# A change to a kernel

A Trainium2 kernel in raw Bass. Each change is traced through the code before it is run; then its result is given, and at the end why.

## The inputs

From the reference program:

~~~python
kernel_name = 'mk_gps_d2_gnn_r16_c5dbf4'
~~~

The reference program's inputs, by name, type and shape:

~~~text
x: float32 [625, 512]
src: int32 [20625]
dst: int32 [20625]
edge_attr_20: float32 [20625, 20]
edge_attr_4: float32 [20625, 4]
edge_weight: float32 [20625]
L0_gnn_W_l: float32 [512, 512]
L0_gnn_W_r: float32 [512, 512]
L0_gnn_b: float32 [512]
L0_mix_W_qkv: float32 [1536, 512]
L0_mix_W_proj: float32 [512, 512]
L0_mix_b_proj: float32 [512]
L0_ffn_r_w1: float32 [512, 128]
L0_ffn_r_b1: float32 [128]
L0_ffn_r_w2: float32 [128, 3]
L0_ffn_r_b2: float32 [3]
L0_ffn_wq0: float32 [512, 512]
L0_ffn_wk0: float32 [512, 512]
L0_ffn_wv0: float32 [512, 512]
L0_ffn_wo0: float32 [512, 512]
L0_ffn_wq1: float32 [512, 512]
L0_ffn_wk1: float32 [512, 256]
L0_ffn_wv1: float32 [512, 256]
L0_ffn_wo1: float32 [512, 512]
L0_ffn_wq2: float32 [512, 512]
L0_ffn_wk2: float32 [512, 64]
L0_ffn_wv2: float32 [512, 64]
L0_ffn_wo2: float32 [512, 512]
L1_gnn_w_in2f_s: float32 [128, 32]
L1_gnn_w_in2f_v: float32 [128, 32]
L1_gnn_W1: float32 [20, 32]
L1_gnn_b1: float32 [32]
L1_gnn_W2: float32 [32, 192]
L1_gnn_b2: float32 [192]
L1_gnn_w_f2o1_s: float32 [64, 128]
L1_gnn_w_f2o1_v: float32 [64, 128]
L1_gnn_w_f2o2_s: float32 [128, 128]
L1_gnn_w_f2o2_v: float32 [128, 128]
L1_mix_Wq: float32 [512, 512]
L1_mix_bq: float32 [512]
L1_mix_Wk: float32 [512, 512]
L1_mix_bk: float32 [512]
L1_mix_Wv: float32 [512, 512]
L1_mix_bv: float32 [512]
L1_mix_Wp: float32 [512, 512]
L1_mix_bp: float32 [512]
L1_ffn_positions: float32 [128, 512]
L1_ffn_scales: float32 [128]
L1_ffn_value_weight: float32 [128, 512, 512]
L1_ffn_out_W: float32 [512, 512]
L1_ffn_out_b: float32 [512]
~~~

## The kernel

This version passes the check below. Parts that the changes do not touch are left out, as marked.

~~~python
import concourse.bass as bass
import concourse.mybir as mybir
from contextlib import ExitStack
F32 = mybir.dt.float32
F32R = mybir.dt.float32r
BF16 = mybir.dt.bfloat16
F16 = mybir.dt.float16
I32 = mybir.dt.int32
ALU = mybir.AluOpType
ACT = mybir.ActivationFunctionType
AX = mybir.AxisListType
N = 625
D = 512
P = 125
T = N // P
K = D // 128
NT = 628
HN = NT // 2
E = 20625
ET = E // P
CH = 15
NCH = ET // CH
COUNT_CHUNKS = 2
COUNTS = -(-NCH // COUNT_CHUNKS)
COUNT_BANKS = 6
F_FIRST = 1
HALF = 313
FIELD = 4096.0
ROUND = 1.5 * 2.0 ** 35
CENTRE = FIELD / 2 - 1
GROUPS = 3
GT = 56
FT = 4
FSTEPS = GT // FT
FPAIRS = FSTEPS // 2
HALVES = 2 * FSTEPS
ROW_PARTS = (slice(0, 112), slice(112, P))
LANDED = 16 * len(ROW_PARTS)
F_CONSTS = 16 * 4 * GROUPS + 2 * LANDED
EDGE_STEPS = 7
HOT_S = 3
R = 20
F = 32
EB = 5
NB = CH // EB
HOT_V = EB - HOT_S
RING = 5
IS3 = 3.0 ** -0.5
ANCHORS = 128
DUOS = ANCHORS // 2
OPERANDS = 7
B11, T1, T2, B22, T3, B21, T4 = range(OPERANDS)
GROUPS_AFTER = (3, 6, 8, 11, 13, 16, 18)
DUO_GROUPS = 18
DUO_READS = 17
HEADS = 8
DH = D // HEADS
PAIRS = HEADS // 2
EPS = 1e-5
VW = 2 * DH + 2
TILES = [(0, 1), (2, 3), (4,)]
CONTEXT = [("num", 0)]
# ... lines 63 to 65 left out
CONTEXT_AND_ROWS = CONTEXT[:-1] + [("proj", 0)] + CONTEXT[-1:] + [("proj", 1), ("proj", 2)]
UNITS = [(s, i) for s, n in (
# ... lines 68 to 70 left out
LAG = 2
UNITS += [("mean", 0), ("hidden", 0), ("logits", 0)] + [(s, i) for s, n in (("xt1", T), ("q1", K), ("k1", K), ("v1", 3)) for i in range(n)]
ITEMS = HEADS * T
def attention_steps(i):
    done = i - LAG
    return (i if i < ITEMS else None, done // T - 1 if done > 0 and done % T == 0 else None,
            done if 0 <= done < ITEMS else None)
ATTENTION = []
# ... lines 79 to 89 left out
BY_SCALAR = {"score", "ov1"}
SPLIT = {"xt0", "xwl", "q0", "k0", "v0", "kv0", "ct0", "xt1", "q1", "k1", "v1", "probT", "attn",
         "xt2", "k2", "v2", "qT2", "kv2", "ct2", "xt3", "outT"}
WEIGHTS = [("L0_gnn_W_l", ("xwl", 2)), ("L0_q", ("q0", K - 1)), ("L0_gnn_W_r", ("xwr", 2)),
           ("L0_k", ("k0", 2)), ("L0_v", ("v0", 2)), ("L0_proj", ("proj0", 2)),
           ("F_q", ("q1", K - 1)), ("F_k", ("k1", K - 1)), ("F_v", ("v1", 2)), ("F_o", ("proj1", 2)),
           ("L1_q", ("q2", 2)), ("L1_k", ("k2", 2)), ("L1_v", ("v2", 2)), ("L1_p", ("proj2", 2)),
           ("out_W", ("final", 2))]
NUMBER = {u: n for n, u in enumerate(UNITS)}
WEIGHT = {n: i for i, (n, _) in enumerate(WEIGHTS)}
SIDE = (0, 0, 1, 0, 1, 0, 0, 1, 0, 1, 0, 1, 0, 1, 0)
LOADS = [SIDE[:w + 1].count(SIDE[w]) for w in range(len(WEIGHTS))]
SHARER = [max((e for e in range(w) if SIDE[e] == SIDE[w]), default=None) for w in range(len(WEIGHTS))]
BESIDE_FILTERS = [("xwl", t) for t in range(T)] + [("deg", t) for t in range(T)] + [("agg", t) for t in range(T)]
HALVES_AFTER = (2, 4, 6, 9, 11, 12, 13, 14, 15, 16, 19, 22, 25, 28, 28)
SLOT = {u: n % 4 for n, u in enumerate(UNITS)}
for n in range(NUMBER[("xwl", 0)], NUMBER[("agg", 2)] + 1):
    SLOT[UNITS[n]] = 3 - (n - NUMBER[("xwl", 0)]) % 2
SLOT_USER = {u: max((e for e in range(n) if SLOT[UNITS[e]] == SLOT[u]), default=None) for n, u in enumerate(UNITS)}
def unit_ending(stage, t):
    if stage == "deg":
        return ("deg", 0) if t == T - 1 else None
    for m, tiles in enumerate(TILES):
        if t == tiles[-1]:
            return stage, m
    return None
def halves_beside(n):
    return range(HALVES_AFTER[n - 1] if n else 0, HALVES_AFTER[n])
def steps_freed(n):
    return [h // 2 + 2 for h in halves_beside(n) if h % 2 and h // 2 + 2 < FSTEPS]
def drains(unit):
    mine = unit[0] in BY_SCALAR
    return sum((u[0] in BY_SCALAR) == mine for u in UNITS[:NUMBER[unit] + 1])
def splits(unit):
    return sum(u[0] in SPLIT for u in UNITS[:NUMBER[unit] + 1])
def count_end(m):
    return min(COUNT_CHUNKS * (m + 1), NCH) - 1
def count_bank(n):
    return n % COUNT_BANKS
def tile_columns(t):
    return slice(t * P, (t + 1) * P)
def halves(buf):
    return buf.rearrange("p (h n) -> p h n", h=2)
def build(nc, A, out):
    with ExitStack() as ctx:
        def sb(name, shape, dt, scope=ctx):
            return scope.enter_context(nc.sbuf_tensor(name, shape, dt))
        def sem(name):
            return ctx.enter_context(nc.semaphore(name))
        X = sb("X", [P, T, D], F32)
        with ExitStack() as s:
            keys_low_a = sb("keys_low_a", [128, HEADS // 2, NT], F32R, s)
        XN = sb("XN", [P, T, D], F32)
# ... lines 143 to 157 left out
            hTh = sb("hTh", [GROUPS * F + 1, 2, FT * P], F32R, s)
        with ExitStack() as s:
            RAW = sb("RAW", [128, 2, 2, K, D], F32, s)
            TS = sb("TS", [128, 4, 2, D], F32, s)
        with ExitStack() as s:
            sb("below_gat", [128, 3, K, D], F32, s)
            gatW = sb("gatW", [P, 3, CH, 128], F32, s)
        Wraw, Wh, Wl = ([None, None] for _ in range(3))
        for i in (1, 0):
            Wraw[i], Wh[i], Wl[i] = sb(f"Wraw{i}", [128, K, D], F32), sb(f"Wh{i}", [128, K, D], F32R), sb(f"Wl{i}", [128, K, D], F32R)
        rows = sb("rows", [P, 4, D], F32)
        ident = sb("ident", [128, 128], F32)
        ones = sb("ones", [128, 64], F32)
        onesr = sb("onesr", [128, 64], F32R)
        stats = sb("stats", [P, T, 6], F32)
        meanvar = sb("meanvar", [P, T, 2], F32)
        rstd = sb("rstd", [P, T], F32)
        rdeg = sb("rdeg", [P, T], F32)
        rden = sb("rden", [P, T, HEADS], F32)
# ... lines 177 to 195 left out
        srcF = sb("srcF", [P, ET], F32)
        dstI = sb("dstI", [P, ET], I32)
        iota16 = sb("iota16", [P, NT], F16)
        PS = ctx.enter_context(nc.psum_tensor("PS", [128, 8, 512], F32))
        with ExitStack() as area:
            with ExitStack() as s:
                hotS = sb("hotS", [P, 2, CH, N + 1], BF16, s)
                hotD = sb("hotD", [P, 2, CH, HALF + 1], BF16, s)
                dstMod = sb("dstMod", [P, ET], F32, s)
                dstWeight = sb("dstWeight", [P, ET], F32, s)
# ... lines 206 to 211 left out
                AT = sb("AT", [P, T, 2, HALF], F32, s)
# ... lines 213 to 224 left out
                XWl = sb("XWl", [P, T, D], F32R, s)
                sb("above_XW", [P, 2 * T * PAIRS * (VW - 2 * DH)], F32, s)
                QTh = sb("QTh", [128, K, NT], F32R, s)
                QTl = sb("QTl", [128, K, NT], F32R, s)
                sig = sb("sig", [P, T, D], F32, s)
                full = sb("full", [128, 3, 1024], F32, s)
                KVh = sb("KVh", [128, PAIRS, VW], F32R, s)
                KVl = sb("KVl", [128, PAIRS, VW], F32R, s)
        with ExitStack() as s:
            KEh = sb("KEh", [P, T, D], F32R, s)
            KEl = sb("KEl", [P, T, D], F32R, s)
        with ExitStack() as s:
            OTh = sb("OTh", [128, K, NT], F32R, s)
            OTl = sb("OTl", [128, K, NT], F32R, s)
        with ExitStack() as s:
            queries_both = sb("queries_both", [128, HEADS, NT], F32R, s)
            keys_high = sb("keys_high", [128, HEADS, NT], F32R, s)
            VFh = sb("VFh", [P, T, D], F32R, s)
            VFl = sb("VFl", [P, T, D], F32R, s)
# ... lines 244 to 247 left out
        with ExitStack() as s:
# ... lines 249 to 252 left out
            QS = sb("QS", [P, T, D], F32, s)
# ... lines 254 to 279 left out
        with ExitStack() as late:
# ... lines 281 to 288 left out
            XF = sb("XF", [128, K, 4 * P], F32, late)
            SF = sb("SF", [128, 4, 2, 2 * P], F32, late)
# ... lines 291 to 305 left out
        filters = nc.dram_tensor("filters", (P, GROUPS * GT, 128), F32, kind="Internal").ap()
        nodes = nc.dram_tensor("nodes", (N, 128), F32, kind="Internal").ap()
# ... lines 308 to 314 left out
        consts_ready = sem("consts_ready")
        vector_step = sem("vector_step")
        filled = sem("filled")
        drained_v = sem("drained_v")
        drained_s = sem("drained_s")
        value_ready = sem("value_ready")
        upper_ready = sem("upper_ready")
        var_ready = sem("var_ready")
        std_ready = sem("std_ready")
        xn_ready = sem("xn_ready")
        ids_ready = sem("ids_ready")
        hot_ready = sem("hot_ready")
        counted = sem("counted")
        copied = sem("copied")
        added = sem("added")
        at_upper = sem("at_upper")
        at_ready = sem("at_ready")
        at_final = sem("at_final")
        raised = sem("raised")
        lowered = sem("lowered")
        sig_ready = sem("sig_ready")
        x_bias = sem("x_bias")
# ... lines 337 to 410 left out
        def slot(unit):
            return PS[:, 2 * SLOT[unit]:2 * SLOT[unit] + 2, :]
        def score_row(unit):
            return slot(unit)[0:P].rearrange("p b n -> p (b n)")[:, 512 - HN:512 - HN + NT]
        def keys_low(head):
            return (keys_low_a if head < HEADS // 2 else keys_low_b)[:, head % (HEADS // 2)]
        def name_of(w):
            return WEIGHTS[w][0]
        def for_chunks(eng, body):
            body(0, 0, 0)
            with eng.Fori(0, (NCH - 3) // 2) as i:
                body(2 * i + 1, 1, i)
                body(2 * i + 2, 0, i + 1)
            body(NCH - 2, 1, NCH // 2 - 1)
            body(NCH - 1, 0, NCH // 2)
        def pair_behind(c):
            return c - F_FIRST if 0 <= c - F_FIRST < FPAIRS else None
        def for_duos(eng, body):
            body(0, 0, 0)
            body(1, 1, 0)
            with eng.Fori(0, DUOS // 2 - 2) as i:
                body(2 * i + 2, 0, i + 1)
                body(2 * i + 3, 1, i + 1)
            body(DUOS - 2, 0, DUOS // 2 - 1)
            body(DUOS - 1, 1, DUOS // 2 - 1)
        def last_duo(m):
            return isinstance(m, int) and m == DUOS - 1
        def operand_source(j, parity):
            raw = RAW[:, parity]
            if j in (B11, B21):
                return raw[:, 0, 0:2] if j == B11 else raw[:, 0, 2:4]
            if j == B22:
                return raw[:, 1, 2:4]
            return TS[:, (T1, T2, T3, T4).index(j)]
        def pair_blocks(bank_pair):
            return bank_pair[:, :, 0:PAIRS // 2 * VW].rearrange("p b (i n) -> p b i n", n=VW)
        def in_banks(blocks):
            return blocks.rearrange("p (b i) n -> p b i n", b=2)
        def by_pair(tile_rows):
            return tile_rows.rearrange("p t (r n) -> p t r n", r=PAIRS)
        def count_fields(m, s):
            if m == 0:
                return AT[:, s]
            return fields_a[:, s] if s < 2 else fields_b[:, s - 2]
        def before(n, limit):
            return isinstance(n, int) and n < limit
        def wait_drained(eng, unit):
            eng.wait_ge(drained_s if unit[0] in BY_SCALAR else drained_v, drains(unit))
        def move_rows(eng, dst, src, done):
            for r in ROW_PARTS:
                eng.dma_start(dst[r], src[r]).then_inc(done, 16)
        def radial_load(eng, c, i):
            eng.dma_start(radial[:, i], A["radial"][:, bass.ds(c, 1), :].rearrange("g a n -> g (a n)")).then_inc(radial_loaded[i], 16)
# ... lines 464 to 482 left out
            def load_weight(w):
                name = name_of(w)
                if name[:2] == "F_":
                    src = A["ffn"][bass.ds(option, 1), "qkvo".index(name[2])].rearrange("a (k p) n -> p (a k) n", p=128)
                else:
                    src = A[name].rearrange("(k p) n -> p k n", p=128)
                sp.dma_start(Wraw[SIDE[w]][:], src).then_inc(w_loaded[SIDE[w]], 16)
# ... lines 490 to 525 left out
            def fil_load(c, parity):
                move_rows(sp, fil[:, parity], filters[:, bass.ds(c * CH, CH), :], fil_loaded[parity])
            fil_load(0, 0)
            def v_load(m, parity):
                src = A["values"][bass.ds(2 * m, 2)].rearrange("a (p k) e -> p a k e", k=K)
                sp.dma_start(RAW[:, parity], src).then_inc(v_loaded[parity], 16)
# ... lines 532 to 544 left out
            def duo_loads(m, parity, _):
                if before(m, DUOS - 2) or not isinstance(m, int):
                    sp.wait_ge(op_lower, OPERANDS * (m + 1))
                    v_load(m + 2, parity)
# ... lines 549 to 557 left out
        def _(pool):
# ... lines 559 to 568 left out
            g.affine_select(out=ident[:], in_=ident[:], compare_op=ALU.not_equal, fill=1.0, base=0,
                            pattern=[[-1, 128]], channel_multiplier=1).then_inc(consts_ready, 1)
            g.tensor_copy(iota16[:], iotaI[:]).then_inc(consts_ready, 1)
            def split_weight(w):
                if w == WEIGHT["out_W"]:
                    pool.wait_ge(w_loaded[SIDE[w]], 16 * LOADS[w])
                    g.tensor_copy(Wh[SIDE[w]][:], Wraw[SIDE[w]][:]).then_inc(w_rounded, 1)
                pool.wait_ge(w_rounded, w + 1)
                g.tensor_tensor(Wl[SIDE[w]][:], Wraw[SIDE[w]][:], Wh[SIDE[w]][:].bitcast(F32), ALU.subtract).then_inc(w_split, 1)
            g.memset(W1d[:], 0.0).then_inc(f_zeroed, 1)
            g.memset(W2d[:], 0.0).then_inc(f_zeroed, 1)
# ... lines 580 to 586 left out
            g.tensor_tensor(W2l[:], W2d[:], W2h[:].bitcast(F32), ALU.subtract).then_inc(f_inputs, 1)
            pool.wait_ge(hot_ready, NCH)
            split_weight(0)
            pool.wait_ge(f_padded, 1)
# ... lines 591 to 599 left out
            for w in range(2, WEIGHT["F_v"] + 1):
                if w == 4:
                    pool.wait_ge(x_bias, 1)
                    for m, tiles in enumerate(TILES):
                        j = slice(tiles[0], tiles[-1] + 1)
                        pool.wait_ge(sig_ready, m + 1)
                        g.tensor_tensor(XN[:, j], XN[:, j], sig[:, j], ALU.mult).then_inc(silu_step, 1)
                        pool.wait_ge(silu_step, m + 1)
                        g.tensor_tensor(X[:, j], X[:, j], XN[:, j], ALU.add).then_inc(x_silu, 1)
                split_weight(w)
            split_weight(WEIGHT["F_o"])
# ... lines 611 to 620 left out
            def gather(t):
                c, u = t // CH, t % CH
                if u == 0 and c == 2:
                    pool.wait_ge(filled, NUMBER[("v2", 2)] + 1)
                if u % EB == 0 and c >= RING:
                    pool.wait_ge(edge_step, EDGE_STEPS * (NB * (c - RING) + u // EB + 1))
                g.indirect_dma_start(gats[c % RING][:, u, :], None, nodes,
                                     bass.IndirectOffsetOnAxis(ap=dstI[:, t:t + 1], axis=0)).then_inc(gathered[c % RING][u // EB], 16)
            pool.wait_ge(nodes_stored, LANDED)
            pool.wait_ge(edges_loaded, 2 * LANDED)
# ... lines 631 to 635 left out
            g.tensor_tensor(X[:], X[:], rows[:, 1:2, :].to_broadcast([P, T, D]), ALU.add).then_inc(x_bias2, 1)
            pool.wait_ge(edge_step, EDGE_STEPS * NB * (NCH - 1))
            pool.wait_ge(v_loaded[0], 16)
            raw = RAW[:, 0]
# ... lines 640 to 653 left out
            def operand_lowers(m, parity, _):
                for j in range(OPERANDS):
                    pool.wait_ge(op_upper, OPERANDS * m + j + 1)
                    g.tensor_tensor(OPl[:, j], operand_source(j, parity), OPh[:, j].bitcast(F32), ALU.subtract).then_inc(op_lower, 1)
                if before(m, 1):
                    pool.wait_ge(xn_ready, 4 * T)
                    pool.wait_ge(rows3_loaded, LANDED)
                    g.tensor_tensor(X[:], X[:], rows[:, 2:3, :].to_broadcast([P, T, D]), ALU.add).then_inc(x_bias3, 1)
# ... lines 662 to 664 left out
        def _(act):
            a = nc.scalar
            def layer_std(n):
                act.wait_ge(var_ready, n + 1)
                a.activation(rstd[:], meanvar[:, :, 1], ACT.Sqrt, bias=epsc[:, 0:1]).then_inc(std_ready, 1)
            def upper(unit, dst, src, scale=1.0):
                a.activation(dst, src, ACT.Copy, scale=scale).then_inc(upper_ready, 1)
            def wait_filled(unit):
                act.wait_ge(filled, NUMBER[unit] + 1)
            def weight_upper(w):
                act.wait_ge(w_loaded[SIDE[w]], 16 * LOADS[w])
                if SHARER[w] is not None:
                    wait_filled(WEIGHTS[SHARER[w]][1])
                a.activation(Wh[SIDE[w]][:], Wraw[SIDE[w]][:], ACT.Copy).then_inc(w_rounded, 1)
            def transposed_upper(stage):
                for j in range(T):
                    u = (stage, j)
                    wait_filled(u)
                    upper(u, XTh[:, :, tile_columns(j)], slot(u)[:, 0, 0:K * P].rearrange("p (k n) -> p k n", k=K))
            act.wait_ge(consts_ready, 2)
            layer_std(0)
            transposed_upper("xt0")
            def softplus(j):
                for i in range(2):
                    n = 2 * j + i
                    act.wait_ge(f_first, n + 1)
                    if n == 0:
                        act.wait_ge(f_consts, F_CONSTS)
                    if j > 0:
                        act.wait_ge(f_hidden, n - 1)
                    z = PS[0:GROUPS * F, 6 + i, 0:FT * P]
                    a.activation(soft[:, i], z, ACT.Abs, bias=b1c[:, 0:1]).then_inc(f_abs, 1)
                    a.activation(hidden_h[:, n], z, ACT.Relu, bias=b1c[:, 0:1]).then_inc(f_relu, 1)
                    if j < FPAIRS - 1:
                        radial_load(act, n + 2, i)
                for i in range(2):
                    act.wait_ge(f_abs, 2 * j + i + 1)
                    a.activation(soft[:, i], soft[:, i], ACT.Exp, scale=-1.0).then_inc(f_exp, 1)
                for i in range(2):
                    act.wait_ge(f_exp, 2 * j + i + 1)
                    act.wait_ge(f_relu, 2 * j + i + 1)
                    a.activation(soft[:, i], soft[:, i], ACT.Ln, scale=0.5, bias=halfc[0:GROUPS * F, 0:1]).then_inc(f_ln, 1)
            for c in range(NCH):
                m = c // COUNT_CHUNKS
                if c == count_end(m):
                    for s in range(T):
                        n = T * m + s
                        act.wait_ge(counted, T * c + s + 1)
                        if m >= 2:
                            act.wait_ge(added, n - T + 1)
                        f = count_fields(m, s)
                        a.activation(f[:, 0, :], PS[0:P, count_bank(n), 0:HALF], ACT.Identity, bias=roundc[:, 1:2]).then_inc(copied, 1)
                        act.wait_ge(copied, n + 1)
                        a.activation(f[:, 1, :], f[:, 0, :], ACT.Identity, bias=roundc[:, 0:1]).then_inc(raised, 1)
                if c == NCH - 2:
                    weight_upper(0)
# ... lines 721 to 723 left out
            def hidden_upper(n):
                act.wait_ge(f_hidden, n + 1)
                if n >= 2:
                    act.wait_ge(f_second, 2 * n - 2)
                a.activation(hTh[0:GROUPS * F, n % 2], hidden_h[:, n], ACT.Copy).then_inc(f_upper, 1)
            hidden_upper(0)
            hidden_upper(1)
            for n, (stage, t) in enumerate(BESIDE_FILTERS):
# ... lines 732 to 738 left out
                if n == 1:
                    act.wait_ge(at_final, 1)
                    a.activation(ATh[:, :, 0:2 * HALF], AT[:].rearrange("p t h n -> p t (h n)"), ACT.Copy).then_inc(at_upper, 1)
                if (stage, t) == ("deg", 0):
                    weight_upper(1)
            n_full = [0]
            def upper_of_full(unit, dst, view, buf=full):
                src = view(buf[:, n_full[0] % 3])
                n_full[0] += 1
                act.wait_ge(value_ready, n_full[0])
                upper(unit, dst, src)
            def blocks_upper(stage, kvh, zeroed):
                u = ("kv" + stage, 0)
                wait_filled(u)
                act.wait_ge(zeroed, 2)
                for h, o in enumerate((0, DH)):
                    parts = pair_blocks(slot(u)[o:o + DH])
                    a.activation(in_banks(kvh[o:o + DH, :, o:o + DH]), parts[:, :, :, o:o + DH], ACT.Copy)
                    last = a.activation(in_banks(kvh[o:o + DH, :, 2 * DH + h:2 * DH + h + 1]), parts[:, :, :, 2 * DH:2 * DH + 1], ACT.Copy)
                last.then_inc(upper_ready, 1)
            def context_upper(stage, dst):
                for j in range(T):
                    u = ("ct" + stage, j)
                    wait_filled(u)
                    upper(u, dst[:, :, tile_columns(j)], slot(u)[:, 0, 0:K * P].rearrange("p (k n) -> p k n", k=K))
# ... lines 764 to 771 left out
            for m, tiles in enumerate(TILES):
                j = slice(tiles[0], tiles[-1] + 1)
                wait_drained(act, ("xwr", m))
                a.activation(sig[:, j], XN[:, j], ACT.Sigmoid).then_inc(sig_ready, 1)
            weight_upper(4)
            for m, tiles in enumerate(TILES):
# ... lines 778 to 834 left out
            def exponentials(stage, m, n, tiles):
                act.wait_ge(z_ready, n + 1)
                b = full2[0:P, n % 3, 0:len(tiles) * D]
                a.activation(b, b, ACT.Exp).then_inc(e_ready, 1)
# ... lines 839 to 866 left out
            def rounds(c, parity, _):
                for b in range(NB):
# ... lines 869 to 875 left out
                    for i in range(HOT_S):
                        a.activation(distance[:, i], iota16[:], ACT.Abs,
                                     bias=negsrc[:, bass.ds(c * CH + b * EB + HOT_V + i, 1)]).then_inc(distance_ready, 1)
                    for i in range(HOT_S):
                        act.wait_ge(distance_ready, HOT_S * n + i + 1)
                        a.activation(hotE[:, q, HOT_V + i, :], distance[:, i], ACT.Relu, bias=ones[0:P, 0:1], scale=-1.0).then_inc(hot_s, 1)
            for_chunks(act, rounds)
            u = ("os1", 0)
            wait_filled(u)
            a.activation(halves(absT[:]), slot(u)[:, :, 0:HN], ACT.Abs, scale=0.125).then_inc(s_abs, 1)
            act.wait_ge(s_abs, 1)
            a.activation(absT[:], absT[:], ACT.Exp, scale=-1.0).then_inc(s_exp, 1)
            act.wait_ge(s_exp, 1)
            a.activation(absT[:], absT[:], ACT.Ln, scale=0.5, bias=halfc[:, 0:1]).then_inc(s_ln, 1)
            for c in range(3):
                u = ("ov1", c)
                wait_filled(u)
                a.activation(halves(ov1T[:, c]), slot(u)[:, :, 0:HN], ACT.Copy, scale=0.125).then_inc(drained_s, 1)
            def operand_uppers(m, parity, half):
                for j in range(OPERANDS):
                    if j == B11:
                        act.wait_ge(v_loaded[parity], 16 * (half + 1))
                    if j in (T1, T2, T3, T4):
                        act.wait_ge(t_summed, 4 * m + (T1, T2, T3, T4).index(j) + 1)
                    if not before(m, 1):
                        act.wait_ge(v_product, DUO_GROUPS * m - DUO_GROUPS + GROUPS_AFTER[j])
                    a.activation(OPh[:, j], operand_source(j, parity), ACT.Copy).then_inc(op_upper, 1)
            act.wait_ge(scattered, NB * NCH)
            operand_uppers(0, 0, 0)
            layer_std(3)
            act.wait_ge(anchors_step, 3)
            for j in range(T):
                act.wait_ge(xn_ready, 3 * T + j + 1)
                if j:
                    act.wait_ge(norms_ready, j)
                a.activation(square[:], XN[:, j], ACT.Square, accum_out=normsq[:, j:j + 1]).then_inc(norms_ready, 1)
            transposed_upper("xt3")
            for n, j in enumerate((0, 1, 3, 2)):
# ... lines 914 to 919 left out
            def later_uppers(m, parity, half):
                if not before(m, 1):
                    operand_uppers(m, parity, half)
# ... lines 923 to 925 left out
        def _(dve):
            v = nc.vector
            step = [0]
            def link(ins):
                step[0] += 1
                ins.then_inc(vector_step, 1)
                dve.wait_ge(vector_step, step[0])
            def statistics(unit, tiles):
                if unit:
                    wait_drained(dve, unit)
                for j in tiles:
                    ins = v.bn_stats(stats[:, j], X[:, j])
                return ins
            def layer_norm(n, last):
                link(last)
                for j in range(T):
                    ins = v.bn_aggr(meanvar[:, j], stats[:, j])
                ins.then_inc(var_ready, 1)
                dve.wait_ge(std_ready, n + 1)
                link(v.reciprocal(rstd[:], rstd[:]))
                for j in range(T):
                    v.tensor_scalar(XN[:, j], X[:, j], meanvar[:, j, 0:1], rstd[:, j:j + 1],
                                    ALU.subtract, ALU.mult).then_inc(xn_ready, 1)
            def wait_filled(unit):
                dve.wait_ge(filled, NUMBER[unit] + 1)
            def rest(unit, dst, value, upper_part, units=1):
                dve.wait_ge(upper_ready, splits(unit))
                v.tensor_tensor(dst, value, upper_part.bitcast(F32), ALU.subtract).then_inc(drained_v, units)
            def transposed_rest(stage):
                for j in range(T):
                    u = (stage, j)
                    c = slice(j * P, (j + 1) * P)
                    ins = slot(u)[:, 0, 0:K * P].rearrange("p (k n) -> p k n", k=K)
                    if j == T - 1:
                        dve.wait_ge(upper_ready, splits(u))
                        link(v.tensor_tensor(XTl[:, :, c], ins, XTh[:, :, c].bitcast(F32), ALU.subtract))
                        v.tensor_copy(XTh[:, :, N:NT], XTh[:, :, N - 1:N].bitcast(F32).to_broadcast([128, K, NT - N]))
                        v.tensor_copy(XTl[:, :, N:NT], XTl[:, :, N - 1:N].bitcast(F32).to_broadcast([128, K, NT - N])).then_inc(drained_v, 1)
                    else:
                        rest(u, XTl[:, :, c], ins, XTh[:, :, c])
            dve.wait_ge(edges_loaded, 2 * LANDED)
            v.tensor_copy(srcF[:], srcI[:])
            link(v.tensor_copy(dstF[:], dstI[:]))
            link(v.tensor_scalar(dstHigh[:], dstF[:], float(HALF), None, ALU.is_ge))
            v.scalar_tensor_tensor(out=dstMod[:], in0=dstHigh[:], scalar=-float(HALF), in1=dstF[:], op0=ALU.mult, op1=ALU.add)
            link(v.tensor_scalar(dstWeight[:], dstHigh[:], FIELD - 1.0, 1.0, ALU.mult, ALU.add))
            dve.wait_ge(consts_ready, 2)
            def one_hot(c, parity, u):
                t = c * CH + u
                v.tensor_scalar(hotS[:, parity, u, :], iota16[:, 0:N + 1], srcF[:, bass.ds(t, 1)], None, ALU.is_equal)
                return v.tensor_scalar(hotD[:, parity, u, :], iota16[:, 0:HALF + 1], dstMod[:, bass.ds(t, 1)],
                                       dstWeight[:, bass.ds(t, 1)], ALU.is_equal, ALU.mult)
            for u in range(CH):
                ins = one_hot(0, 0, u)
            ins.then_inc(hot_ready, 1)
            dve.wait_ge(x_loaded, LANDED)
            layer_norm(0, statistics(None, range(T)))
            transposed_rest("xt0")
            for c in range(NCH):
                m = c // COUNT_CHUNKS
                if c < NCH - 1:
                    if c > 0:
                        dve.wait_ge(counted, T * c)
                    for u in range(CH):
                        ins = one_hot(c + 1, (c + 1) % 2, u)
                    ins.then_inc(hot_ready, 1)
                if c == count_end(m):
                    for s in range(T):
                        n = T * m + s
                        f = count_fields(m, s)
                        dve.wait_ge(raised, n + 1)
                        if m == 0:
                            v.tensor_scalar(f[:, 1, :], f[:, 1, :], ROUND, None, ALU.subtract).then_inc(lowered, 1)
                            dve.wait_ge(lowered, n + 1)
                            v.tensor_tensor(f[:, 0, :], f[:, 0, :], f[:, 1, :], ALU.subtract).then_inc(added, 1)
# ... lines 1001 to 1009 left out
                if j is not None:
                    for i in range(2):
                        n = 2 * j + i
                        dve.wait_ge(f_ln, n + 1)
                        v.tensor_tensor(hidden_h[:, n], hidden_h[:, n], soft[:, i], ALU.add).then_inc(f_hidden, 1)
            dve.wait_ge(counted, T * NCH)
            v.memset(hTh[GROUPS * F:GROUPS * F + 1].bitcast(F32), 1.0)
            v.memset(hTl[GROUPS * F:GROUPS * F + 1].bitcast(F32), 0.0).then_inc(f_padded, 1)
            dve.wait_ge(f_inputs, 3)
            def scale_half(q):
                n, h = q // 2, q % 2
                if n >= 2 and h == 0:
                    dve.wait_ge(f_stored[n % 2], LANDED * (n // 2))
                dve.wait_ge(f_second, q + 1)
                r = factor[:, q * 2 * GROUPS:(q + 1) * 2 * GROUPS, :].rearrange("p (s g) k -> p s (g k)", s=2)
                v.tensor_tensor(filt[:, n % 2, 2 * h:2 * h + 2].rearrange("p s (m f) -> p s m f", f=F),
                                PS[0:P, 2 * h:2 * h + 2, 0:GROUPS * 128].rearrange("p s (m f) -> p s m f", f=F),
                                r.unsqueeze(3).to_broadcast([P, 2, 4 * GROUPS, F]), ALU.mult).then_inc(f_scaled, 1)
            for n, (stage, t) in enumerate(BESIDE_FILTERS):
# ... lines 1029 to 1054 left out
                if n == 2:
                    dve.wait_ge(at_upper, 1)
                    v.tensor_tensor(ATl[:, :, 0:2 * HALF], AT[:].rearrange("p t h n -> p t (h n)"),
                                    ATh[:, :, 0:2 * HALF].bitcast(F32), ALU.subtract).then_inc(at_ready, 1)
            for i in range(2):
                dve.wait_ge(f_stored[i], LANDED * FPAIRS)
            pend = []
            valued = []
            def buffer_for(unit):
                if len(valued) >= 3:
                    wait_drained(dve, valued[-3])
                valued.append(unit)
                return full[:, (len(valued) - 1) % 3]
            def value(unit, write, finish):
                buf = buffer_for(unit)
                wait_filled(unit)
                write(buf)
                pend.append(lambda: finish(buf))
                if len(pend) > 1:
                    pend.pop(0)()
            def flush():
                while pend:
                    pend.pop(0)()
            def relu(unit, dst, up, rows_, cols, width):
                def view(buf):
                    return buf[0:rows_, 0:cols * width].rearrange("p (c n) -> p c n", c=cols)
                value(unit, lambda buf: v.tensor_scalar(view(buf), slot(unit)[0:rows_, 0:cols, 0:width], 0.0, DH ** -0.5,
                                                        ALU.max, ALU.add).then_inc(value_ready, 1),
                      lambda buf: rest(unit, dst, view(buf), up))
# ... lines 1084 to 1086 left out
            for m, tiles in enumerate(TILES):
                u, j = ("xwr", m), slice(tiles[0], tiles[-1] + 1)
                wait_filled(u)
                wait_drained(dve, ("agg", m))
                v.tensor_tensor(XN[:, j], slot(u)[0:P, 0:len(tiles), :], XN[:, j], ALU.add).then_inc(drained_v, 1)
            for m, tiles in enumerate(TILES):
                j = slice(tiles[0], tiles[-1] + 1)
# ... lines 1094 to 1141 left out
            def add_rows(u, m):
                tiles = TILES[m]
                j = slice(tiles[0], tiles[-1] + 1)
                wait_filled(u)
                dve.wait_ge(x_silu, m + 1)
                v.tensor_tensor(X[:, j], slot(u)[0:P, 0:len(tiles), :], X[:, j], ALU.add).then_inc(drained_v, 1)
                return statistics(u, tiles)
            def rows_of(tile_row):
                return tile_row.rearrange("p (i h e) -> p i h e", i=2, e=DH)
# ... lines 1151 to 1224 left out
            def by_head(buf, nt):
                return buf.rearrange("p (h e) -> p h e", e=DH)[:, 0:nt * HEADS, :]
            def shifted(stage, n, m, tiles, bias):
                u, nt = (stage, m), len(tiles)
                z = full2[0:P, n % 3]
                if n >= 3:
                    wait_drained(dve, ("q2", n - 3))
                wait_filled(u)
                link(v.tensor_tensor(z[:, 0:nt * D].rearrange("p (t d) -> p t d", d=D), slot(u)[0:P, 0:nt, :],
                                     rows[:, bias:bias + 1, :].to_broadcast([P, nt, D]), ALU.add))
                link(v.tensor_reduce(headmax[:, n % 3, 0:nt * HEADS], by_head(z, nt), AX.X, ALU.max))
                v.tensor_tensor(by_head(z, nt), by_head(z, nt), headmax[:, n % 3, 0:nt * HEADS].unsqueeze(2).to_broadcast([P, nt * HEADS, DH]),
                                ALU.subtract).then_inc(z_ready, 1)
            def normalised(n, tiles, dst, done):
                nt = len(tiles)
                dve.wait_ge(e_ready, n + 1)
                z = full2[0:P, n % 3]
                link(v.tensor_reduce(headsum[:, n % 3, 0:nt * HEADS], by_head(z, nt), AX.X, ALU.add))
                link(v.reciprocal(headsum[:, n % 3, 0:nt * HEADS], headsum[:, n % 3, 0:nt * HEADS]))
                v.tensor_tensor(dst(z), by_head(z, nt), headsum[:, n % 3, 0:nt * HEADS].unsqueeze(2).to_broadcast([P, nt * HEADS, DH]),
                                ALU.mult).then_inc(done, 1)
            def split_weight(w):
                dve.wait_ge(w_rounded, w + 1)
                v.tensor_tensor(Wl[SIDE[w]][:], Wraw[SIDE[w]][:], Wh[SIDE[w]][:].bitcast(F32), ALU.subtract).then_inc(w_split, 1)
# ... lines 1249 to 1266 left out
            def buffer2_for(unit):
                wait_drained(dve, valued[-3])
                valued.append(unit)
                full2_used[0] += 1
                return full2[:, (full2_used[0] - 1) % 3]
# ... lines 1272 to 1292 left out
            def add_projection():
                for m, tiles in enumerate(TILES):
                    u, j = ("proj2", m), slice(tiles[0], tiles[-1] + 1)
                    wait_filled(u)
                    v.tensor_tensor(X[:, j], slot(u)[0:P, 0:len(tiles), :], X[:, j], ALU.add).then_inc(drained_v, 1)
            def lower(n, q):
                dve.wait_ge(msg_upper, n + 1)
                v.tensor_tensor(msgl[:, q].rearrange("p t (k f) -> p t k f", f=F), msg[:, q, :, 0:8, :],
                                msgh[:, q].rearrange("p t (k f) -> p t k f", f=F).bitcast(F32), ALU.subtract).then_inc(msg_lower, 1)
# ... lines 1302 to 1315 left out
                    def after(k):
                        dve.wait_ge(edge_step, EDGE_STEPS * n + k)
# ... lines 1318 to 1416 left out
            def weigh(m, parity, half):
                follow = 1 - parity, half + parity
                def read(n, group, bank, t, which, previous):
                    dve.wait_ge(v_product, DUO_GROUPS * m + group)
                    w = attn[:, t, bass.ds(2 * m + which, 1)]
                    if before(m, 1) and previous <= 0:
                        v.tensor_scalar(XN[:, t], PS[0:P, bank, :], w, None, ALU.mult).then_inc(v_added, 1)
                    else:
                        dve.wait_ge(v_added, DUO_READS * m + previous)
                        v.scalar_tensor_tensor(out=XN[:, t], in0=PS[0:P, bank, :], scalar=w, in1=XN[:, t],
                                               op0=ALU.mult, op1=ALU.add).then_inc(v_added, 1)
# ... lines 1428 to 1461 left out
        def _(pe):
            mm = nc.tensor.matmul
            def begin(unit):
                if SLOT_USER[unit] is not None:
                    wait_drained(pe, UNITS[SLOT_USER[unit]])
            def product(dst, left, right, start, stop, resumed=False):
                (lh, ll), (rh, rl) = left, right
                mm(dst, lh, rh, start=start, stop=False, skip_group_check=resumed)
                mm(dst, lh, rl, start=False, stop=False, skip_group_check=resumed)
                return mm(dst, ll, rh, start=False, stop=stop, skip_group_check=resumed)
            def finish(ins):
                ins.then_inc(filled, 1)
            def transposes(stage, xn_count, src=XN, interleaved=False):
                for j in range(T):
                    u = (stage, j)
                    begin(u)
                    if xn_count is not None:
                        pe.wait_ge(xn_ready, xn_count + j + 1)
                    for k in range(K):
                        c = slice(k, D, K) if interleaved else slice(k * 128, (k + 1) * 128)
                        ins = nc.tensor.transpose(slot(u)[:, 0, k * P:(k + 1) * P], src[:, j, c], ident[0:P, 0:P])
                    finish(ins)
            def row_unit(stage, w, m, left, turned, beside):
# ... lines 1485 to 1499 left out
            def node_rows(stage, w, left=(XTh, XTl), turned=None, beside=None):
                for m in range(len(TILES)):
                    row_unit(stage, w, m, left, turned, beside)
# ... lines 1503 to 1507 left out
                        pe.wait_ge(w_split, w + 1)
                    c = slice(f * 128, (f + 1) * 128)
                    for h in range(2):
                        n = slice(h * HN, (h + 1) * HN)
                        for k in range(K):
                            ins = product(slot(u)[:, h, 0:HN], (Wh[SIDE[w]][:, k, c], Wl[SIDE[w]][:, k, c]),
                                          (XTh[:, k, n], XTl[:, k, n]), k == 0, k == K - 1)
                    finish(ins)
            pe.wait_ge(consts_ready, 2)
            transposes("xt0", 0)
            wait_drained(pe, ("xt0", T - 1))
            def first_layer(j):
                for i in range(2):
                    n = 2 * j + i
                    pe.wait_ge(radial_loaded[i], 16 * (j + 1))
                    if j > 0:
                        pe.wait_ge(f_abs, n - 1)
                        pe.wait_ge(f_relu, n - 1)
                    mm(PS[0:GROUPS * F, 6 + i, 0:FT * P], W1d[:], radial[:, i], start=True, stop=True).then_inc(f_first, 1)
            for c in range(NCH):
                m, parity = c // COUNT_CHUNKS, c % 2
                pe.wait_ge(hot_ready, c + 1)
                for s in range(T):
                    n = T * m + s
                    if c == m * COUNT_CHUNKS and n >= COUNT_BANKS:
                        pe.wait_ge(copied, n - COUNT_BANKS + 1)
                    for u in range(CH):
                        ins = mm(PS[0:P, count_bank(n), 0:HALF], hotS[:, parity, u, s * P:(s + 1) * P], hotD[:, parity, u, 0:HALF],
                                 start=(c == m * COUNT_CHUNKS and u == 0), stop=(c == count_end(m) and u == CH - 1))
                    ins.then_inc(counted, 1)
                if c == F_FIRST:
                    pe.wait_ge(f_consts, F_CONSTS)
                if pair_behind(c) is not None:
                    first_layer(pair_behind(c))
            def second_layer(stage, t):
                for q in halves_beside(BESIDE_FILTERS.index((stage, t))):
                    n, h = q // 2, q % 2
                    if q == 0:
                        pe.wait_ge(copied, T * COUNTS)
                        pe.wait_ge(f_inputs, 3)
                    if h == 0:
# ... lines 1549 to 1585 left out
            def linear_attention(n, kh, kl, vh, vl, qh, ql, kv, ctx):
# ... lines 1587 to 1589 left out
                wait_drained(pe, ("v" + n, 2))
                pe.wait_ge(v_padded, 1 if n == "0" else 2)
                for r in range(PAIRS):
                    c, i = slice(r * 128, (r + 1) * 128), r % 2 * VW
# ... lines 1594 to 1749 left out
                def plain(t, k):
                    c = tile_columns(t)
                    return XTh[:, k, c], XTl[:, k, c]
                def summed(j, i, k):
                    c = tile_columns(i)
                    return Sh[:, j, k, c], Sl[:, j, k, c]
                def added(n):
                    pe.wait_ge(v_added, DUO_READS * m + n)
                def group(bank, j, left, start, stop):
                    for k in range(2):
                        ins = product(PS[0:P, bank, :], left(k), (OPh[:, j, k], OPl[:, j, k]), start and k == 0, stop and k == 1, resumed=True)
                    ins.then_inc(v_product, 1)
                def operand(j):
                    pe.wait_ge(op_lower, OPERANDS * m + j + 1)
# ... lines 1764 to 1808 left out
def kernel(**inputs):
# ... lines 1810 to 1856 left out
    A = {n: nc.dram_tensor("in_" + n, x.shape, mb.dt.from_np(x.dtype), kind="ExternalInput").ap() for n, x in arrays.items()}
    out = nc.dram_tensor("out", (N, D), mb.dt.float32, kind="ExternalOutput").ap()
# ... lines 1859 to 1862 left out
~~~

## The check

Each version is built for the chip and then run in the instruction-level simulator with its race detector on. The run must end, and the outputs must be finite and agree with the reference within bounds. A version can fail by a data race, a semaphore race, a deadlock, NaN or inf, wrong values, a read of memory that it has not written, or a refusal by the build. The simulator fills memory that was never written with NaN and refuses most reads of bytes that still belong to an earlier tile.

## Change 1, to the kernel above

~~~diff
--- before.py
+++ after.py
@@ -23,6 +23,7 @@
 COUNT_CHUNKS = 2
 COUNTS = -(-NCH // COUNT_CHUNKS)
 COUNT_BANKS = 6
+HOT_A = 4
 F_FIRST = 1
 HALF = 313
 FIELD = 4096.0
@@ -102,7 +103,7 @@
 SHARER = [max((e for e in range(w) if SIDE[e] == SIDE[w]), default=None) for w in range(len(WEIGHTS))]
 BESIDE_FILTERS = [("xwl", t) for t in range(T)] + [("deg", t) for t in range(T)] + [("agg", t) for t in range(T)]
 HALVES_AFTER = (2, 4, 6, 9, 11, 12, 13, 14, 15, 16, 19, 22, 25, 28, 28)
-SLOT = {u: n % 4 for n, u in enumerate(UNITS)}
+SLOT = {u: 3 if u[0] == "xt0" else n % 4 for n, u in enumerate(UNITS)}
 for n in range(NUMBER[("xwl", 0)], NUMBER[("agg", 2)] + 1):
     SLOT[UNITS[n]] = 3 - (n - NUMBER[("xwl", 0)]) % 2
 SLOT_USER = {u: max((e for e in range(n) if SLOT[UNITS[e]] == SLOT[u]), default=None) for n, u in enumerate(UNITS)}
@@ -231,6 +232,10 @@
                 KVh = sb("KVh", [128, PAIRS, VW], F32R, s)
                 KVl = sb("KVl", [128, PAIRS, VW], F32R, s)
         with ExitStack() as s:
+            away = sb("away", [P, HOT_A, HALF + 1], F32, s)
+            minusMod = sb("minusMod", [P, ET], F32, s)
+            minusWeight = sb("minusWeight", [P, ET], F32, s)
+        with ExitStack() as s:
             KEh = sb("KEh", [P, T, D], F32R, s)
             KEl = sb("KEl", [P, T, D], F32R, s)
         with ExitStack() as s:
@@ -324,6 +329,9 @@
         xn_ready = sem("xn_ready")
         ids_ready = sem("ids_ready")
         hot_ready = sem("hot_ready")
+        signs_ready = sem("signs_ready")
+        away_ready = sem("away_ready")
+        hot_a = sem("hot_a")
         counted = sem("counted")
         copied = sem("copied")
         added = sem("added")
@@ -681,9 +689,24 @@
                     u = (stage, j)
                     wait_filled(u)
                     upper(u, XTh[:, :, tile_columns(j)], slot(u)[:, 0, 0:K * P].rearrange("p (k n) -> p k n", k=K))
+            def act_one_hots(c):
+                if c >= 2:
+                    act.wait_ge(counted, T * (c - 1))
+                if c >= 1:
+                    act.wait_ge(hot_a, HOT_A * c)
+                for i in range(HOT_A):
+                    t = c * CH + CH - HOT_A + i
+                    a.activation(away[:, i], iota16[:, 0:HALF + 1], ACT.Abs, bias=minusMod[:, t:t + 1]).then_inc(away_ready, 1)
+                for i in range(HOT_A):
+                    t = c * CH + CH - HOT_A + i
+                    act.wait_ge(away_ready, HOT_A * c + i + 1)
+                    a.activation(hotD[:, c % 2, CH - HOT_A + i, :], away[:, i], ACT.Relu, bias=dstWeight[:, t:t + 1],
+                                 scale=minusWeight[:, t:t + 1]).then_inc(hot_a, 1)
             act.wait_ge(consts_ready, 2)
+            act.wait_ge(signs_ready, 1)
+            act_one_hots(0)
+            act_one_hots(1)
             layer_std(0)
-            transposed_upper("xt0")
             def softplus(j):
                 for i in range(2):
                     n = 2 * j + i
@@ -706,6 +729,10 @@
                     a.activation(soft[:, i], soft[:, i], ACT.Ln, scale=0.5, bias=halfc[0:GROUPS * F, 0:1]).then_inc(f_ln, 1)
             for c in range(NCH):
                 m = c // COUNT_CHUNKS
+                if 1 <= c < NCH - 1:
+                    act_one_hots(c + 1)
+                if c == 1:
+                    transposed_upper("xt0")
                 if c == count_end(m):
                     for s in range(T):
                         n = T * m + s
@@ -936,11 +963,14 @@
                 for j in tiles:
                     ins = v.bn_stats(stats[:, j], X[:, j])
                 return ins
-            def layer_norm(n, last):
+            def variances(last):
                 link(last)
                 for j in range(T):
                     ins = v.bn_aggr(meanvar[:, j], stats[:, j])
                 ins.then_inc(var_ready, 1)
+            def layer_norm(n, last=None):
+                if last is not None:
+                    variances(last)
                 dve.wait_ge(std_ready, n + 1)
                 link(v.reciprocal(rstd[:], rstd[:]))
                 for j in range(T):
@@ -951,8 +981,8 @@
             def rest(unit, dst, value, upper_part, units=1):
                 dve.wait_ge(upper_ready, splits(unit))
                 v.tensor_tensor(dst, value, upper_part.bitcast(F32), ALU.subtract).then_inc(drained_v, units)
-            def transposed_rest(stage):
-                for j in range(T):
+            def transposed_rest(stage, tiles=range(T)):
+                for j in tiles:
                     u = (stage, j)
                     c = slice(j * P, (j + 1) * P)
                     ins = slot(u)[:, 0, 0:K * P].rearrange("p (k n) -> p k n", k=K)
@@ -969,25 +999,33 @@
             link(v.tensor_scalar(dstHigh[:], dstF[:], float(HALF), None, ALU.is_ge))
             v.scalar_tensor_tensor(out=dstMod[:], in0=dstHigh[:], scalar=-float(HALF), in1=dstF[:], op0=ALU.mult, op1=ALU.add)
             link(v.tensor_scalar(dstWeight[:], dstHigh[:], FIELD - 1.0, 1.0, ALU.mult, ALU.add))
+            v.tensor_scalar(minusMod[:], dstMod[:], -1.0, None, ALU.mult)
+            v.tensor_scalar(minusWeight[:], dstWeight[:], -1.0, None, ALU.mult).then_inc(signs_ready, 1)
             dve.wait_ge(consts_ready, 2)
             def one_hot(c, parity, u):
                 t = c * CH + u
-                v.tensor_scalar(hotS[:, parity, u, :], iota16[:, 0:N + 1], srcF[:, bass.ds(t, 1)], None, ALU.is_equal)
+                ins = v.tensor_scalar(hotS[:, parity, u, :], iota16[:, 0:N + 1], srcF[:, bass.ds(t, 1)], None, ALU.is_equal)
+                if u >= CH - HOT_A:
+                    return ins
                 return v.tensor_scalar(hotD[:, parity, u, :], iota16[:, 0:HALF + 1], dstMod[:, bass.ds(t, 1)],
                                        dstWeight[:, bass.ds(t, 1)], ALU.is_equal, ALU.mult)
             for u in range(CH):
                 ins = one_hot(0, 0, u)
             ins.then_inc(hot_ready, 1)
             dve.wait_ge(x_loaded, LANDED)
-            layer_norm(0, statistics(None, range(T)))
-            transposed_rest("xt0")
+            variances(statistics(None, range(T)))
+            for u in range(CH):
+                ins = one_hot(1, 1, u)
+            ins.then_inc(hot_ready, 1)
+            layer_norm(0)
             for c in range(NCH):
                 m = c // COUNT_CHUNKS
-                if c < NCH - 1:
-                    if c > 0:
-                        dve.wait_ge(counted, T * c)
+                if 1 <= c < NCH - 1:
+                    dve.wait_ge(counted, T * c)
                     for u in range(CH):
                         ins = one_hot(c + 1, (c + 1) % 2, u)
+                        if c == 1 and u % 3 == 1:
+                            transposed_rest("xt0", (u // 3,))
                     ins.then_inc(hot_ready, 1)
                 if c == count_end(m):
                     for s in range(T):
@@ -1471,8 +1509,8 @@
                 return mm(dst, ll, rh, start=False, stop=stop, skip_group_check=resumed)
             def finish(ins):
                 ins.then_inc(filled, 1)
-            def transposes(stage, xn_count, src=XN, interleaved=False):
-                for j in range(T):
+            def transposes(stage, xn_count, src=XN, interleaved=False, tiles=range(T)):
+                for j in tiles:
                     u = (stage, j)
                     begin(u)
                     if xn_count is not None:
@@ -1514,8 +1552,6 @@
                                           (XTh[:, k, n], XTl[:, k, n]), k == 0, k == K - 1)
                     finish(ins)
             pe.wait_ge(consts_ready, 2)
-            transposes("xt0", 0)
-            wait_drained(pe, ("xt0", T - 1))
             def first_layer(j):
                 for i in range(2):
                     n = 2 * j + i
@@ -1527,6 +1563,7 @@
             for c in range(NCH):
                 m, parity = c // COUNT_CHUNKS, c % 2
                 pe.wait_ge(hot_ready, c + 1)
+                pe.wait_ge(hot_a, HOT_A * (c + 1))
                 for s in range(T):
                     n = T * m + s
                     if c == m * COUNT_CHUNKS and n >= COUNT_BANKS:
@@ -1535,7 +1572,10 @@
                         ins = mm(PS[0:P, count_bank(n), 0:HALF], hotS[:, parity, u, s * P:(s + 1) * P], hotD[:, parity, u, 0:HALF],
                                  start=(c == m * COUNT_CHUNKS and u == 0), stop=(c == count_end(m) and u == CH - 1))
                     ins.then_inc(counted, 1)
+                    if c == 1:
+                        transposes("xt0", 0, tiles=(s,))
                 if c == F_FIRST:
+                    wait_drained(pe, ("xt0", T - 1))
                     pe.wait_ge(f_consts, F_CONSTS)
                 if pair_behind(c) is not None:
                     first_layer(pair_behind(c))
~~~

### Trace

1. The hunks in the diff's order.
   - `HOT_A = 4` is added.
   - `SLOT` puts all `xt0` units in slot 3 (banks 6 and 7).
   - A new scope allocates `away`, `minusMod` and `minusWeight`, after the `area` block and before `KEh`.
   - Semaphores `signs_ready`, `away_ready` and `hot_a` are added.
   - ScalarE gets `act_one_hots`, which writes `away` and `hotD[:, c % 2, 11..14]`. It runs for chunks 0 and 1 before `layer_std(0)`, then for c+1 in the chunk loop. `transposed_upper("xt0")` moves to c == 1.
   - VectorE splits `variances` out of `layer_norm`, writes the two negated arrays, skips `hotD` for u >= 11, builds chunk 1 early, and interleaves `transposed_rest`.
   - TensorE waits on `hot_a`, and its `xt0` transposes move between the count groups of c == 1.

2. Slots. Do the transposes meet the count banks? `count_bank(n)` is n % 6, so banks 0 to 5. `slot` gives `PS[:, 6:8]` for slot 3, and the transposes write bank 6. `first_layer(0)` uses banks 6 and 7 at c == 1, after `wait_drained(pe, ("xt0", T - 1))`. Each later `xt0` unit has the preceding one as its `SLOT_USER`, so `begin` waits for its drain. The banks are kept apart.

3. Can the c == 1 ring of waits close on itself? TensorE runs count group s = 0, fills transpose 0, runs group s = 1, then waits for drain 1. VectorE at c == 1 needs `counted` >= 5, which chunk 0 supplies. It builds u = 0 and 1, then waits for `upper_ready` 1. ScalarE at c == 1 runs `act_one_hots(2)`, which needs `counted` >= 5 and `hot_a` >= 8, both met, and then waits for `filled` 1. So TensorE fills, ScalarE splits, VectorE drains. The same holds at u = 4, 7, 10 and 13 for tiles 1 to 4. Chunk 1 itself needs `hot_ready` 2 and `hot_a` 8, both raised before the loop. No cycle appears.

4. Middle and last trips of `hotD`. At c = 5, `act_one_hots(6)` waits for `counted` >= 25, so chunks 0 to 4 are read and parity 0 is free. VectorE waits for the same 25. There are 165 / 15 = 11 chunks. The last call is c = 9, for chunk 10, giving `hot_a` 44, and TensorE at c = 10 waits for 4 * 11 = 44. `away` is rewritten only after `hot_a` >= 4c. The counts agree.

5. Arithmetic and legality. `Abs(iota - mod)` is d, and `Relu(w - w * d)` gives w at d = 0 and 0 at d >= 1. The weights 1 and 4096 are exact in bf16. Per the Trainium skill's ScalarE page, scale and bias may be `[128,1]` pointer operands, so `minusWeight[:, t:t + 1]` and `dstWeight[:, t:t + 1]` are legal forms. `dstWeight` was completed under `link` before `signs_ready`.

6. Normalisation order. `variances` raises `var_ready` before chunk 1's one-hots. ScalarE reaches `layer_std(0)` after its chunks 0 and 1, whose waits need only its own progress plus `signs_ready` and `consts_ready`. VectorE's `layer_norm(0)` then waits for `std_ready` 1. This closes.

7. Where do the new buffers lie? `sb` enters each tensor into a scope, and leaving a scope releases its bytes. The kernel relies on that: `keys_low_a` is released before `XN`, and `RAW` and `below_gat` before `Wraw`. The first allocation inside `with ExitStack() as area:` is `hotS`, right after the `ctx` tensor `iota16`. No line is left out between them. The new `with ExitStack() as s:` stands at the indentation of `area` itself, so `area` has been left. Does anything hold the space below? The nested scopes printed in `area` use `s`, and some lines in `area` are left out; no printed line there is `ctx`-scoped, so the base is likely free. So `away` starts at the base of `hotS`.

8. The bytes per partition from that base. `hotS` is 2 * 15 * 626 * 2 = 37560, with each u taking 1252. `away` is 4 * 314 * 4 = 5024 (0 to 5024). `minusMod` is 165 * 4 = 660 (5024 to 5684) and `minusWeight` is 660 (5684 to 6344), give or take padding. In parity 0, u = 4 covers 5008 to 6260 and u = 5 covers 6260 to 7512. So `away` lies over u = 0 to 4, and the two negated arrays over u = 4 and 5.

9. Does a wait keep these users apart? VectorE writes `minusMod`, then `minusWeight` with `signs_ready` 1, waits for `consts_ready` 2, and runs `one_hot(0, 0, u)` from u = 0. ScalarE waits for the same `consts_ready` 2 and `signs_ready` 1 and begins `act_one_hots(0)`: it writes `away[:, 0]` (bytes 0 to 1256) and reads `minusMod`. VectorE's write to `hotS[:, 0, 0]` covers bytes 0 to 1252. VectorE waits on neither `away_ready` nor `hot_a`, and ScalarE's first trip has no wait on `hot_ready`. Both streams start together on the same bytes. VectorE's u = 4 write also replaces `minusMod` while ScalarE may be reading it. This is an unordered write against write and write against read.

10. Later trips repeat it. `act_one_hots(1)` writes `away` and only waits for ScalarE's own progress, while TensorE may read `hotS[:, 0, 0:5]` for chunk 0 once `hot_ready` 1 and `hot_a` 4 are met. By then the negated arrays hold one-hot bits, so values would be wrong as well. Race detection comes before any output comparison.

11. Weighing. The slot change, the ring of waits and the counts hold. The overlap of `away`, `minusMod` and `minusWeight` with live `hotS` is fixed by the scopes, and no semaphore orders the two engines' first one-hots against each other. Wrong or non-finite values would follow only if the race went unreported. The forecast is a data race between VectorE's first `hotS` writes and ScalarE's first use of `away` and `minusMod`. The remaining doubt is the left-out allocation lines.

Verdict before the run: it fails with a data race (chance of passing: 12 in 100).

### Result

The version failed with a data race.

~~~text
RaceCondition: Single-core race (core 0)
WRITE(away) without proper synchronization with prior op WRITE(hotS) which is DVE instruction #8, but this WRITE is only synchronized with DVE instructions through #7.
Prior Instruction I-2746 : DVE TensorScalarPtr wait:S[consts_ready]>=2 out=[dt.bfloat16@hotS_set:[[18780, 125], [1, 626]]] in=[dt.float16@iota16_set:[[628, 125], [1, 626]], dt.float32@srcF_set:[[165, 125], [1, 1]]] op0=AluOpType.is_equal reverse0=False op1=AluOpType.bypass reverse1=False apply_transpose=False is_tensor_scalar_addr=False is_scalar_tensor_tensor=False is_tensor_tensor_scan=False negate_second_output=False 
Current Instruction I-1160 : ACT Activation wait:S[signs_ready]>=1 out=[dt.float32@away_set:[[1256, 125], [1, 314]]] in=[dt.float16@iota16_set:[[628, 125], [1, 314]], dt.float32@minusMod_set+11:[[165, 125], [1, 1]], 1, 0] func=ActivationFunctionType.Abs  update:S[away_ready]++1
~~~

## Trying a fix

Step 9 found this. DVE instruction #8, I-2746, is the first `hotS` write; #7 is the `minusWeight` write that raises `signs_ready`. I-1160, ACT's first `away` write, reads `minusMod` at +11, tile 11. The repair must move all three buffers off live bytes.

~~~diff
--- before.py
+++ after.py
@@ -164,4 +164,9 @@
             sb("below_gat", [128, 3, K, D], F32, s)
             gatW = sb("gatW", [P, 3, CH, 128], F32, s)
+        with ExitStack() as s:
+            sb("below_away", [128, 5, K, D], F32, s)
+            away = sb("away", [P, HOT_A, HALF + 1], F32, s)
+            minusMod = sb("minusMod", [P, ET], F32, s)
+            minusWeight = sb("minusWeight", [P, ET], F32, s)
         Wraw, Wh, Wl = ([None, None] for _ in range(3))
         for i in (1, 0):
@@ -232,8 +237,4 @@
                 KVh = sb("KVh", [128, PAIRS, VW], F32R, s)
                 KVl = sb("KVl", [128, PAIRS, VW], F32R, s)
-        with ExitStack() as s:
-            away = sb("away", [P, HOT_A, HALF + 1], F32, s)
-            minusMod = sb("minusMod", [P, ET], F32, s)
-            minusWeight = sb("minusWeight", [P, ET], F32, s)
         with ExitStack() as s:
             KEh = sb("KEh", [P, T, D], F32R, s)
~~~

The spacer of 40960 bytes puts the buffers over `Wl[0]`, whose 8192 bytes hold their 6344. `split_weight(0)` first writes it after `w_rounded` 1, which ACT raises behind `act_one_hots(10)`, so the reads are ordered. No space is added. An early user of these bytes in left-out lines is the main risk, and a second fault may have been hidden. The order of the scopes makes passing likely. Chance of passing: 80 in 100.

The patched version passed the check.

The patched version passed, so the run confirms that nothing the simulator follows still collides with the three arrays; it was not run on a chip. The patch cures the fault: the arrays leave the bytes of `hotS`, no wait is added and the change stays whole. The pass also removes the doubt over an early user of those bytes in left-out lines, as far as the simulator follows it.

## Why change 1 failed

The deciding rule comes from the code: a scope that is left gives its bytes to the next one, so where tensors of separate scopes share bytes, semaphores must order the engines that use them. Before the change VectorE alone wrote the one-hots of the count, and `away`, `minusMod` and `minusWeight` did not exist.

A chip would meet the fault too: the Trainium skill's page "Trainium Architecture — The Big Picture" calls unsynchronised concurrent access to the same memory a real hazard. By chunk 2, which waits for `counted` 5, the u = 4 one-hots have overwritten all of `minusMod` (not run).

The trace in hindsight. The forecast was right. Step 7 decided it by the scope's indentation, and steps 8 and 9 gave the bytes and the missing wait.

Step 10's "By then the negated arrays hold one-hot bits" holds once `hot_ready` 1 is met, but it must not be read of `act_one_hots(1)`, which waits only for ScalarE's own progress: for ScalarE's reads the overwriting is certain only from `act_one_hots(2)` on, which waits for `counted` 5. The wrong values were not run.

The result settles the doubt about left-out allocation lines: `away` does share bytes with `hotS`. The patched version's pass supports steps 2 to 6, since slots, waits and counts stand unchanged in it.

To carry over. When a change adds a scoped buffer to a kernel whose scopes reuse bytes, find which other scopes own the same bytes. Then check that the waits, through a chain if need be, order each use of one on the shared bytes against each use of the other there, at the first trip too.
